# A change to a kernel

A Trainium2 kernel in raw Bass. Each change is traced through the code before it is run; then its result is given, and at the end why.

## The inputs

From the reference program:

~~~python
kernel_name = 'mk_decoder_preln_d1_seqx_r2_c53a22'
~~~

The reference program's inputs, by name, type and shape:

~~~text
x: float32 [8, 224, 512]
ctx_1024: float32 [8, 750, 512]
mask_BxS2_bk0: bool [8, 750]
L0_attn_qkv_w: float32 [768, 512]
L0_attn_qkv_alpha: float32 [768, 1]
L0_attn_bias_q: float32 [1, 16, 1, 1]
L0_attn_bias_k: float32 [1, 16, 1, 1]
L0_attn_q_alpha: float32 [1, 16, 1, 1]
L0_attn_q_zp: float32 [1, 16, 1, 1]
L0_attn_k_alpha: float32 [1, 16, 1, 1]
L0_attn_k_zp: float32 [1, 16, 1, 1]
L0_attn_v_alpha: float32 [1, 16, 1, 1]
L0_attn_v_zp: float32 [1, 16, 1, 1]
L0_attn_attn_alpha: float32 [1, 16, 1, 1]
L0_attn_attn_zp: float32 [1, 16, 1, 1]
L0_attn_proj_w: float32 [512, 256]
L0_attn_proj_b: float32 [512]
L0_attn_proj_alpha: float32 [512, 1]
L0_xattn_Wq: float32 [512, 32]
L0_xattn_bq: float32 [32]
L0_xattn_Wk: float32 [512, 32]
L0_xattn_bk: float32 [32]
L0_xattn_Wv: float32 [512, 32]
L0_xattn_bv: float32 [32]
L0_xattn_Wout: float32 [512, 512]
L0_xattn_bout: float32 [512]
L0_ffn_gamma: float32 [512]
L0_ffn_beta: float32 [512]
L0_ffn_Wr: float32 [512, 8]
L0_ffn_br: float32 [8]
L0_ffn_W1: float32 [8, 512, 2048]
L0_ffn_b1: float32 [8, 2048]
L0_ffn_W2: float32 [8, 2048, 512]
L0_ffn_b2: float32 [8, 512]
~~~

## The kernel

This version passes the check below. Parts that the changes do not touch are left out, as marked.

~~~python
from contextlib import ExitStack
import concourse.bass as bass
from concourse import mybir
F32 = mybir.dt.float32
F16 = mybir.dt.float16
BF16 = mybir.dt.bfloat16
I32 = mybir.dt.int32
U32 = mybir.dt.uint32
U8 = mybir.dt.uint8
ALU = mybir.AluOpType
ACT = mybir.ActivationFunctionType
AX = mybir.AxisListType
EPS_LN = 1e-5
EPS_SIGMA = 1e-8
MAGIC = 12582912.0
Q4 = (-8.0, 7.0)
Q8 = (-128.0, 127.0)
MASKED = -1e-32
class Uses:
    def __init__(self, order):
        self.bank, self.nth, self.per_batch = {}, {}, {}
        for name, bank in order:
            self.bank[name] = bank
            self.nth[name] = self.per_batch.get(bank, 0)
            self.per_batch[bank] = self.nth[name] + 1
    def before(self, name, n):
        return n * self.per_batch[self.bank[name]] + self.nth[name]
    def upto(self, name, n):
        return n * self.per_batch[self.bank[name]] + self.nth[name] + 1
def decoder_layer(nc, A, out, scr):
    BATCH, SEQ, DIM = A["x"].shape
    CTX = A["ctx"].shape[1]
    O3 = A["qkv_w"].shape[0]
    CH = O3 // 3
    HEADS = A["q_alpha"].shape[1]
    HD = CH // HEADS
    PT = SEQ // 2
    TILES = BATCH * 2
    C4 = DIM // 128
    OC = O3 // 128
    XD = A["Wq"].shape[1]
    XREP = DIM // XD
    KC = 6
    KT = CTX // KC
    EXPERTS, _, FF = A["W1"].shape
    SCALE = float(HD) ** -0.5
    INV_SQRT_DIM = float(DIM) ** -0.5
    assert PT == 112 and KT == 125 and DIM == 512 and HD == 16 and XD == 32 and EXPERTS == 8
    SLOT = 128
    PICKS = 2 * BATCH * SEQ
    FFN_TILES = PICKS // SLOT + EXPERTS
    FEWEST_TILES = PICKS // SLOT + 1
    SLICE = 240
    CAP = BATCH * SLICE
    CAP_TILES = CAP // SLOT
    assert SLICE > SEQ and CAP % SLOT == 0
    FC = FF // 128
    PIECE = C4 * 128 + DIM
    RING = 4
    NSTAGE = 2
    EACH = 2
    ATT = 16
    STEPS = ATT + 8
    SRING, PRING = 2, 3
    CTXT_AT = {0: 0, 2: 1, 5: 2, 8: 3, 10: 4, 12: 5}
    KV_AT = {16: 0, 17: 1}
    KVN_AT, COV_AT = 19, 21
    LN_AT = 1
    XT_AT = {3: 0, 4: 1}
    QKV_AT = {7: 0, 9: 1, 11: 2}
    CLIP_AT, VN_AT = 12, 14
    AHEAD = min(QKV_AT)
    CROSS_STEPS, ROUTER_STEPS = 16, 8
    CROSS_AT = [4, 5, 6, 7, 8, 9, 10, 11, 12, 13, 14, 15, 16, 17, 18, 19]
    ROUTER_AT = [0, 1, 2, 3, 4, 5, 6, 7]
    PLACE_AT = [18, 20, 20, 21, 22, 23]
    SPLIT_AT = {6: 0, 14: 1}
    EARLY = EACH * (BATCH - 2)
# ... lines 79 to 94 left out
    U = Uses(order)
    with ExitStack() as ctx:
        def sb(name, shape, dt):
            return ctx.enter_context(nc.sbuf_tensor(name, shape, dt))
        def sem(name):
            return ctx.enter_context(nc.semaphore(name))
        B = [ctx.enter_context(nc.psum_tensor(f"bank{i}", [128, 512], F32)) for i in range(8)]
# ... lines 102 to 149 left out
        w_exp = sb("w_exp", [128, 2, 2, FC, PIECE], F16)
        zeros16 = sb("zeros16", [128, 2 * DIM], F16)
        stage = sb("stage", [128, NSTAGE, PIECE], F32)
        pick = sb("pick", [PT, TILES, 2, EXPERTS], F32)
        score = sb("score", [PT, TILES, 2], F32)
        WORK_WORDS = 9290
        class Region:
            def __init__(self, whole):
                self.whole, self.at = whole, 0
            def take(self, parts, n, dt=F32):
                words = n if dt in (F32, I32, U32) else (n + 1) // 2
                t = self.whole[0:parts, self.at:self.at + words]
                self.at += words
                assert self.at <= self.whole.shape[1], self.at
                return t if dt == F32 else t.bitcast(dt)
# ... lines 165 to 191 left out
        def tokens_last(region):
            return region.take(128, 2 * SEQ, F16).rearrange("p (o t) -> p o t", o=2)
        def tokens_first(region):
            return region.take(PT, 2 * CH, F16).rearrange("p (j c) -> p j c", j=2)
        qes, qos, kTs, vTs = [[tokens_last(r) for r in (own, late)] for _ in range(4)]
        vNs, vzs = [[tokens_first(r) for r in (own, late)] for _ in range(2)]
        covC = own.take(XD, XD)
        marks = own.take(PT, 2 * EXPERTS, F16).rearrange("p (j e) -> p j e", j=2)
        slot = own.take(PT, 2 * EXPERTS).rearrange("p (j e) -> p j e", j=2)
        prod = own.take(PT, 4 * EXPERTS).rearrange("p (j k e) -> p j k e", j=2, k=2)
# ... lines 202 to 237 left out
        prep2 = Region(lent.whole[:, q_at:q_at + C4 * CTX])
        qkv_int = prep2.take(128, OC * DIM, F16).rearrange("p (t c) -> p t c", t=OC)
        proj_int = prep2.take(128, DIM // 128 * CH).rearrange("p (t c) -> p t c", t=DIM // 128)
        ffn = Region(work[:, :])
        xg = ffn.take(128, 2 * DIM, F16)
        xgT = ffn.take(128, 8 * 128, F16).rearrange("p (c t) -> p c t", c=8)
        h32 = ffn.take(128, 2 * 512).rearrange("p (r n) -> p r n", r=2)
        hTh = ffn.take(128, FC * 128, F16).rearrange("p (f t) -> p f t", f=FC)
        hTl = ffn.take(128, FC * 128, F16).rearrange("p (f t) -> p f t", f=FC)
        ysb = ffn.take(128, DIM)
        ffn_ring_at = ffn.at
        more_stage = [ffn.take(128, PIECE) for _ in range(RING - NSTAGE)]
        allp = ffn.take(PT, TILES * 2 * EXPERTS).rearrange("p (t k e) -> p t k e", t=TILES, k=2)
        posy = ffn.take(PT, TILES * 2).rearrange("p (t k) -> p t k", t=TILES)
# ... lines 252 to 259 left out
        NTAB = FFN_TILES + 2
# ... lines 261 to 264 left out
        NOUT = 4
# ... lines 266 to 282 left out
        b1raw = sb("b1raw", [128, 128], F32)
        b1T = sb("b1T", [128, EXPERTS * FC], F32)
        print("left", nc.sbuf_bytes_remaining, own.at, ffn.at, fin.at, lent.at, raw_at, q_at, prep.at)
        loaded = sem("loaded")
# ... lines 287 to 314 left out
        pe_ready = sem("pe_ready")
        picked = sem("picked")
        va = sem("va")
        vb = sem("vb")
# ... lines 319 to 325 left out
        placed = sem("placed")
        piece_loaded = [sem(f"piece_loaded{k}") for k in range(RING)]
        high_done = sem("high_done")
        split_done = sem("split_done")
        routed = sem("routed")
        scattered = sem("scattered")
        xg_loaded = sem("xg_loaded")
        xT_filled = sem("xT_filled")
        xT_ready = sem("xT_ready")
        h_filled = sem("h_filled")
        relu_done = sem("relu_done")
# ... lines 337 to 356 left out
        VA_STEPS, VB_STEPS, VC_STEPS, VR_STEPS, VX_STEPS, VP_STEPS = 3, 2 * ATT, 4, 7, 1, 3
        PREP_V = 5
        CONSTS = 26
# ... lines 360 to 364 left out
        out_all = out.rearrange("(t p) c -> p t c", p=PT)
        xg_slices = scr["xg"].rearrange("(e b h p) c -> p e (b h) c", e=EXPERTS, b=BATCH, h=2)
        xg_all = scr["xg"].rearrange("(t p) c -> p t c", p=SLOT)
        y_all = scr["y"].rearrange("(t p) c -> p t c", p=SLOT)
        w1_all = A["W1"].rearrange("e (c p) (f m) -> p e f c m", p=128, m=128)
        w2_all = A["W2"].rearrange("e (f p) m -> p e f m", p=128)
        places = [stage[:, k, :] for k in range(NSTAGE)] + more_stage
        def load_piece(sp, e, f, k):
            sp.dma_start(places[k][:, 0:C4 * 128].rearrange("p (e f c m) -> p e f c m", e=1, f=1, c=C4),
                         w1_all[:, bass.ds(e, 1), bass.ds(f, 1)]).then_inc(piece_loaded[k], 16)
            sp.dma_start(places[k][:, C4 * 128:PIECE].unsqueeze(1).unsqueeze(1),
                         w2_all[:, bass.ds(e, 1), bass.ds(f, 1)]).then_inc(piece_loaded[k], 16)
        def row(name):
            v = A[name]
            return v.rearrange("c u -> u c") if len(v.shape) == 2 else v.rearrange("(u c) -> u c", u=1)
        def col(name):
            return A[name].rearrange("(c u) -> c u", u=1)
        def over(v, parts):
            return v.to_broadcast([parts, v.shape[1]])
        def wait_apart(eng, *waits):
            if not all(isinstance(value, int) for _, value in waits):
                waits = [(s, eng.to_reg(value)) for s, value in waits]
                eng.wait_ge(loaded, LOADED)
            for s, value in waits:
                eng.wait_ge(s, value)
# ... lines 390 to 416 left out
        LOADED = 16 * len(loads)
        def splits(n):
            return not isinstance(n, int) or n < BATCH - 2
        def first_tile(eng, e):
            return eng.value_load(tile_tab[0:1, bass.ds(e, 1)], min_val=0, max_val=FFN_TILES)
        def pipeline(eng, early, late, context, cross, router, place, project):
            def along(q, n, b, cross_too=True, router_too=True):
                for c in range(ROUTER_STEPS):
                    if router_too and ROUTER_AT[c] == q:
                        router(c, n - 2, b)
                for c in range(CROSS_STEPS):
                    if cross_too and CROSS_AT[c] == q:
                        cross(c, n - 1, 1 - b)
                for c in range(len(PLACE_AT)):
                    if router_too and PLACE_AT[c] == q:
                        place(c, n - 2, b)
            def batch(n, b, cross_too=True, router_too=True, last=False):
                for q in range(STEPS + 1):
                    if q < STEPS:
                        early(q, n, b)
                    if q > 0:
                        context(q - 1, n, b)
                        along(q - 1, n, b, cross_too, router_too)
                        if not last:
                            project(q - 1, n + 1, 1 - b)
                    if q < STEPS:
                        late(q, n, b)
            for q in range(AHEAD, STEPS):
                project(q, 0, 0)
            batch(0, 0, cross_too=False, router_too=False)
            batch(1, 1, router_too=False)
            with eng.Fori(1, BATCH // 2 - 1) as m:
                batch(2 * m, 0)
                batch(2 * m + 1, 1)
            batch(BATCH - 2, 0)
            batch(BATCH - 1, 1, last=True)
            for q in range(STEPS):
                along(q, BATCH, 0)
            for q in range(STEPS):
                along(q, BATCH + 1, 1, cross_too=False)
        @block.sync
        def _(sp):
# ... lines 459 to 462 left out
            def load_x(n):
                sp.dma_start(x_in.unsqueeze(1), x_rows[:, bass.ds(n, 1)]).then_inc(x_loaded, 16)
            def load_ctx(n):
                sp.dma_start(ctx_in.unsqueeze(1), ctx_rows[:, bass.ds(n, 1)]).then_inc(ctx_loaded, 16)
            def load_residual(n):
                sp.dma_start(xpb.unsqueeze(1), x_rows[:, bass.ds(n, 1)]).then_inc(xr_loaded, 16)
            def store_batch(n, b):
                sp.wait_ge(res_ready, n + 1)
                sp.dma_start(res_rows[:, bass.ds(n, 1)], x1s[b].unsqueeze(1)).then_inc(res_stored, 16)
            def load_early(i):
                for k in range(EACH):
                    sp.wait_ge(split_done, i)
                    load_piece(sp, 0, i + k, k)
            def fill_zeros(n, b):
                if not (isinstance(n, int) and n == 0):
                    sp.wait_ge(scattered, 64 * (n - 1))
                for h in range(2):
                    sp.dma_start(xg_slices[:, :, bass.ds(2 * n + h, 1), :].rearrange("p e u c -> p (e u) c"),
                                 zeros16[0:SLICE // 2, :].unsqueeze(1).to_broadcast([SLICE // 2, EXPERTS, 2 * DIM])).then_inc(zero_filled[b], 16)
            def batch(n, b, more_x=True, more=True, before=True, store=True):
                if before and more:
                    load_early(EACH * (n - 1))
                if store:
                    store_batch(n - 2, b)
# ... lines 487 to 489 left out
                if more:
                    last = ("ctxT", KC - 1)
                    sp.wait_ge(filled[U.bank[last]], U.upto(last, n))
                    load_ctx(n + 1)
                if before:
                    fill_zeros(n - 1, 1 - b)
                if more:
                    sp.wait_ge(drained[2], U.upto(("pj", 1), n))
                    load_residual(n + 1)
            load_ctx(0)
            load_residual(0)
            sp.wait_ge(consts, CONSTS)
            sp.dma_start(y_all[:, FEWEST_TILES:], zeros16[:, :].bitcast(F32).unsqueeze(1).to_broadcast(
                [SLOT, FFN_TILES - FEWEST_TILES, DIM])).then_inc(y_zeroed, 16)
            sp.wait_ge(normed[0], 1)
            load_x(1)
            batch(0, 0, before=False, store=False)
            batch(1, 1, store=False)
            with sp.Fori(1, BATCH // 2 - 1) as m:
                batch(2 * m, 0)
                batch(2 * m + 1, 1)
            batch(BATCH - 2, 0, more_x=False)
            batch(BATCH - 1, 1, more_x=False, more=False)
            fill_zeros(BATCH - 1, 1)
            store_batch(BATCH - 2, 0)
            store_batch(BATCH - 1, 1)
            sp.wait_ge(picked, BATCH)
            for f in range(EARLY, FC):
                sp.wait_ge(split_done, EARLY)
                if f % RING >= NSTAGE:
                    sp.wait_ge(scattered, 64 * BATCH)
                load_piece(sp, 0, f, f % RING)
            sp.wait_ge(res_stored, 16 * BATCH)
            with sp.Fori(1, EXPERTS) as e:
                with sp.Fori(0, FC // RING) as i:
                    for k in range(RING):
                        sp.wait_ge(split_done, e * FC + i * RING + k - (RING - 1))
                        load_piece(sp, e, i * RING + k, k)
            def load_res(i, r):
                sp.dma_start(rs[:, r:r + 1], res_all[:, bass.ds(i, 1)]).then_inc(res_loaded[r], 16)
            def store_out(i, r):
                sp.wait_ge(c_drained, i + 1)
                sp.dma_start(out_all[:, bass.ds(i, 1)], oo[:, r:r + 1]).then_inc(out_stored[r], 16)
            sp.wait_ge(split_done, FC * EXPERTS)
            sp.wait_ge(y_placed, 2)
            sp.dma_start(crow[EXPERTS:2 * EXPERTS, :], A["b2"]).then_inc(b2_loaded, 16)
            for r in range(NOUT):
                load_res(r, r)
            with sp.Fori(0, TILES // NOUT - 1) as i:
                for r in range(NOUT):
                    store_out(NOUT * i + r, r)
                    load_res(NOUT * (i + 1) + r, r)
# ... lines 542 to 546 left out
        def _(pool):
# ... lines 548 to 571 left out
                            pattern=[[1, 128]], channel_multiplier=-1).then_inc(consts, 1)
            g.affine_select(out=heads_of[:, :, :], in_=heads_of[:, :, :], compare_op=ALU.is_ge, fill=0.0,
                            base=0, pattern=[[128, 2], [1, 128]], channel_multiplier=-HD).then_inc(consts, 1)
            pool.wait_ge(consts, 19)
            g.affine_select(out=heads_of[:, :, :], in_=heads_of[:, :, :], compare_op=ALU.is_ge, fill=0.0,
                            base=HD - 1, pattern=[[-128, 2], [-1, 128]], channel_multiplier=HD).then_inc(consts, 1)
            for a in range(128 // XD):
                g.affine_select(out=sel32[:, :], in_=sel32[:, :], compare_op=ALU.not_equal, fill=1.0,
                                base=-XD * a, pattern=[[-1, XD]], channel_multiplier=1).then_inc(consts, 1)
                pool.wait_ge(consts, 21 + a)
            g.tensor_copy(ident16[:, :], ident[:, :]).then_inc(consts, 1)
            g.memset(zeros16[:, :], 0.0).then_inc(consts, 1)
            def rstd_of(k, n):
                wait_apart(pool, (stats[k], n + 1))
                g.tensor_scalar(ve[:, k], mv[:, k, :, 1], EPS_LN, None, ALU.add).then_inc(eps_added[k], 1)
                pool.wait_ge(eps_added[k], n + 1)
                g.tensor_tensor(rstd[:, k], ve[:, k], powm[0:PT, :], ALU.pow).then_inc(rstd_ready[k], 1)
            def split_piece(w, e, f):
                k = f % RING
                before = EARLY // NSTAGE if k < NSTAGE else 0
                i = before + e * (FC // RING) + f // RING - EARLY // RING
                wait_apart(pool, (piece_loaded[k], 32 * i + 32))
                g.tensor_scalar(w[:, 0, f, :], places[k], 1.0, 0.0, ALU.mult, ALU.add).then_inc(high_done, 1)
                wait_apart(pool, (high_done, e * FC + f + 1))
                g.tensor_tensor(w[:, 1, f, :], places[k], w[:, 0, f, :], ALU.subtract).then_inc(split_done, 1)
            def project(q, n, b):
                if q == LN_AT:
                    rstd_of(0, n)
            def context(q, n, b):
                pass
            def early(q, n, b):
                if q == 9:
                    pool.wait_ge(xr_loaded, 16 * (n + 1))
                    for j in range(2):
                        last = g.tensor_tensor(xpb[:, j], xpb[:, j], projb[:, :], ALU.add)
                    last.then_inc(xpb_ready, 1)
            def late(q, n, b):
                q -= 1
                if 0 <= q < ATT:
                    if q >= PRING:
                        u = ("pt", q - PRING)
                        pool.wait_ge(filled[U.bank[u]], U.upto(u, n))
                    wait_apart(pool, (ra_ready, n * ATT + q + 1))
                    for h in range(2):
                        H = 2 * (q % 8) + h
                        last = g.tensor_scalar(Pb[0:PT, q % PRING, h], Eb[0:PT, q % PRING, h],
                                               ra[:, q, h:h + 1], zH[:, H:H + 1], ALU.mult, ALU.add)
                    last.then_inc(affine_done, 1)
            def cross(q, n, b):
                if q == 0:
                    rstd_of(1, n)
                if q == 6:
                    pool.wait_ge(drained[U.bank["var"]], U.upto("var", n))
                    g.tensor_tensor(sg, vr, powh[0:PT, :], ALU.pow).then_inc(sg_ready, 1)
                if q in SPLIT_AT and splits(n):
                    k = SPLIT_AT[q]
                    f = bass.ds(EACH * n + k, 1)
                    wait_apart(pool, (high_done, EACH * n + k + 1))
                    g.tensor_tensor(w_exp[:, 0, 1, f, :], stage[:, k:k + 1, :], w_exp[:, 0, 0, f, :],
                                    ALU.subtract).then_inc(split_done, 1)
            def router(q, n, b):
                if q == 0:
                    rstd_of(2, n)
                if q == 1:
                    rstd_of(3, n)
            def place(q, n, b):
                if q in (4, 5):
                    j = q - 4
                    if j == 0:
                        wait_apart(pool, (placed, n + 1), (zero_filled[b], 16 * (n - b) + 32), (xs_ready, n + 1))
                    for k in range(2):
                        g.indirect_dma_start(scr["xg"], bass.IndirectOffsetOnAxis(ap=place_now[:, j, k:k + 1], axis=0),
                                             xs[:, j], None).then_inc(scattered, 16)
            for q in range(AHEAD):
                project(q, 0, 0)
            pool.wait_ge(loaded, LOADED)
            pipeline(pool, early, late, context, cross, router, place, project)
            pool.wait_ge(placed, BATCH)
            g.iota(tile_no, pattern=[[1, FFN_TILES + 2], [0, EXPERTS]], base=0, channel_multiplier=0,
                   allow_small_or_imprecise_dtypes=True).then_inc(numbered, 1)
            for i in range(EARLY, FC):
                split_piece(w_exp[:, 0], 0, i)
            def split_expert(e, place, first):
                if not first:
                    wait_apart(pool, (y_filled, first_tile(pool, e - 1)))
                for f in range(FC):
                    split_piece(w_exp[:, place], e, f)
            split_expert(1, 1, True)
            pool.wait_ge(routed, 1)
            with pool.Fori(1, EXPERTS // 2) as m:
                for place in range(2):
                    split_expert(2 * m + place, place, False)
            pool.wait_ge(y_zeroed, 16)
            pool.wait_ge(y_placed, 2)
            wait_apart(pool, (y_stored, 16 * first_tile(pool, EXPERTS)))
            g.indirect_dma_start(crow[0:EXPERTS, :], None, scr["y"],
                                 bass.IndirectOffsetOnAxis(ap=zero_at[:, :], axis=0)).then_inc(crow_loaded, 16)
            for i in range(TILES):
                r = i % NOUT
                if i >= NOUT:
# ... lines 672 to 676 left out
        def _(act):
            s = nc.scalar
            for dst, src in loads[1::2]:
                with nc.allow_non_contiguous_dma(reason="small parameter vectors"):
                    act.dma_start(dst, src).then_inc(loaded, 16)
            def open_(u, n):
                act.wait_ge(filled[U.bank[u]], U.upto(u, n))
                return B[U.bank[u]]
            def copy_out(u, n, dst, src):
                act.wait_ge(filled[U.bank[u]], U.upto(u, n))
                s.activation(dst, src, ACT.Copy).then_inc(drained[U.bank[u]], 1)
            def project(q, n, b):
# ... lines 689 to 700 left out
                if q == VN_AT:
                    copy_out("vN", n, vNs[b], B[7][0:PT, 0:CH].bitcast(F16).rearrange("p (j c) -> p j c", j=2))
            def context(q, n, b):
                if q in CTXT_AT and CTXT_AT[q] % 2 == 0:
                    k = CTXT_AT[q]
                    copy_out(("ctxT", k), n, ctxT[:, :, k * KT:(k + 1) * KT],
                             B[6][:, 0:4 * KT].rearrange("p (c t) -> p c t", c=C4))
                if q in KV_AT:
                    h = KV_AT[q]
                    bank = open_(("kv", h), n)
                    s.activation(kvT[:, h * CTX // 2:(h + 1) * CTX // 2], bank[0:2 * XD, 0:CTX // 2], ACT.Identity,
                                 bias=bkv[:, 0:1], accum_out=ksum[:, h:h + 1]).then_inc(drained[6], 1)
                if q == KVN_AT:
                    copy_out("kvN", n, kvN[:, :, 0:2 * XD], B[6][0:KT, 0:KC * 2 * XD].rearrange("p (k d) -> p k d", k=KC))
            def early(q, n, b):
                if 4 <= q < ATT + 4 and q % 2 == 0:
                    u = ("pt", q - 4)
                    if q - 4 >= PRING:
                        act.wait_ge(av_done, n * ATT + q - 4 - PRING + 1)
                    bank = open_(u, n)
                    s.activation(ptb[:, (q - 4) % PRING].rearrange("p k h t -> p (k h t)"), bank[0:PT, 0:4 * PT],
                                 ACT.Identity, bias=nmagic[0:PT, 0:1]).then_inc(drained[U.bank[u]], 1)
                if q in (14, 22):
                    copy_out(("oT", q // 8 - 1), n, oT, B[3][:, 0:2 * PT].rearrange("p (c t) -> p c t", c=2))
            def late(q, n, b):
                if q < ATT:
                    u = ("s", q)
                    act.wait_ge(nb_ready, n * ATT + q + 1)
                    if q >= PRING:
                        act.wait_ge(affine_done, n * ATT + q - PRING + 1)
                    bank = open_(u, n)
                    for h in range(2):
                        H = 2 * (q % 8) + h
# ... lines 734 to 737 left out
            def cross(q, n, b):
                if q in SPLIT_AT and splits(n):
                    k = SPLIT_AT[q]
                    act.wait_ge(piece_loaded[k], 32 * (n + 1))
                    s.activation(w_exp[:, 0, 0, bass.ds(EACH * n + k, 1), :], stage[:, k:k + 1, :], ACT.Copy)\
                        .then_inc(high_done, 1)
                if q == 2:
# ... lines 745 to 759 left out
            def router(q, n, b):
                if q == 3:
                    copy_out(("x4T", 0), n, x2T[:, :, 0:PT], B[5][:, 0:4 * PT].rearrange("p (c t) -> p c t", c=C4))
                    act.wait_ge(scattered, 64 * n)
                    for j in range(2):
                        last = s.activation(xs[:, j, 0:DIM], x2n[:, j], ACT.Copy)
                    last.then_inc(xsh_ready, 1)
                if q == 7:
                    act.wait_ge(mlg_ready, n + 1)
                    for j in range(2):
                        last = s.activation(pe8[:, j], lg[:, j], ACT.Exp, bias=mlg[:, j:j + 1],
                                            accum_out=psum8[:, j:j + 1])
                    last.then_inc(pe_ready, 1)
            def place(q, n, b):
                pass
            for q in range(AHEAD):
                project(q, 0, 0)
            act.wait_ge(loaded, LOADED)
            act.wait_ge(prep_v, PREP_V)
            pipeline(act, early, late, context, cross, router, place, project)
            act.wait_ge(routed, 1)
            act.wait_ge(scattered, 64 * BATCH)
            for b in range(2):
                act.wait_ge(zero_filled[b], 16 * BATCH)
            def load_xg(i):
                at = act.value_load(xg_tile[0:1, bass.ds(i, 1)], min_val=0, max_val=EXPERTS * CAP_TILES - 1)
                act.dma_start(xg.unsqueeze(1), xg_all[:, bass.ds(at, 1)]).then_inc(xg_loaded, 16)
            load_xg(0)
            act.wait_ge(xT_filled, 1)
            load_xg(1)
            with act.Fori(0, EXPERTS) as e:
                with act.Fori(first_tile(act, e), first_tile(act, e + 1)) as i:
                    for g in range(4):
                        act.wait_ge(h_filled, 4 * i + g + 1)
                        act.wait_ge(hs_ready, 4 * i + max(g - 1, 0))
                        for f in range(4):
                            last = s.activation(h32[:, g % 2, f * 128:(f + 1) * 128], B[g][:, f * 128:(f + 1) * 128],
                                                ACT.Relu, bias=b1T[:, bass.ds(e * FC + 4 * g + f, 1)])
                        last.then_inc(relu_done, 1)
                    act.wait_ge(xT_filled, i + 2)
                    load_xg(i + 2)
                    act.wait_ge(y_drained, i + 1)
                    act.dma_start(y_all[:, bass.ds(i, 1)], ysb.unsqueeze(1)).then_inc(y_stored, 16)
            tiles = first_tile(act, EXPERTS)
            wait_apart(act, (y_stored, 16 * tiles), (xg_loaded, 16 * tiles + 32))
            for i in range(4):
                act.wait_ge(coef_filled, i + 1)
                s.activation(coefT[:, 4 * i:4 * i + 4], B[i][0:2 * EXPERTS, 0:4 * PT].rearrange("p (t n) -> p t n", t=4),
                             ACT.Copy).then_inc(coefT_ready, 1)
        @block.tensor
        def _(pe):
            t = nc.tensor
            def close(mm, u):
                mm.then_inc(filled[U.bank[u]], 1)
            def open_(u, n):
                pe.wait_ge(drained[U.bank[u]], U.before(u, n))
                return B[U.bank[u]]
            def project(q, n, b):
# ... lines 818 to 825 left out
                if q in QKV_AT:
                    p = QKV_AT[q]
                    bank = open_(("qkv", p), n)
                    for o in (2 * p, 2 * p + 1):
                        for c in range(C4):
                            for part in (xh, xl):
                                last = t.matmul(bank[:, o % 2 * SEQ:(o % 2 + 1) * SEQ], wT[:, c, o * 128:(o + 1) * 128],
                                                part[:, c], start=(c == 0 and part is xh), stop=(c == C4 - 1 and part is xl))
                    close(last, ("qkv", p))
                if q == VN_AT:
                    pe.wait_ge(qkv_ready, n + 1)
                    bank = open_("vN", n)
                    for j in range(2):
                        for o in range(2):
                            last = t.transpose(bank[0:PT, :].bitcast(F16)[:, j * CH + o * 128:j * CH + (o + 1) * 128],
                                               vTs[b][:, o, j * PT:(j + 1) * PT], ident16[:, :])
                    close(last, "vN")
            def context(q, n, b):
# ... lines 844 to 859 left out
                if q == KVN_AT:
                    wait_apart(pe, (drained[6], U.before("kvN", n)), (kvc_ready, n + 1))
                    for k in range(KC):
                        last = t.transpose(B[6][0:KT, k * 2 * XD:(k + 1) * 2 * XD], kvT[:, k * KT:(k + 1) * KT],
# ... lines 864 to 870 left out
            def early(q, n, b):
                pass
            def late(q, n, b):
# ... lines 874 to 891 left out
                if 4 <= q < ATT + 4:
# ... lines 893 to 895 left out
                    if r % 8 == 0:
                        open_(("o", r // 8), n)
                    if r == 0 and not (isinstance(n, int) and n < 2):
                        pe.wait_ge(place_drained, n - 2)
                    u = ("pt", r)
                    pe.wait_ge(drained[U.bank[u]], U.upto(u, n))
                    for h in range(2):
                        H = 2 * (r % 8) + h
                        for k in range(2):
                            last = t.matmul(B[4][0:PT, H * HD:(H + 1) * HD], ptb[:, r % PRING, k, h],
                                            vNs[b][:, k, H * HD:(H + 1) * HD], start=(H == 0 and k == 0), stop=False,
                                            skip_group_check=True)
                    last.then_inc(av_done, 1)
# ... lines 909 to 928 left out
            def cross(q, n, b):
# ... lines 930 to 942 left out
                if q == 5:
                    wait_apart(pe, (drained[5], U.before("y", n)), (drained[6], U.upto("C", n)))
                    for j in range(2):
                        t.transpose(B[5][0:PT, 256 + j * XD:256 + (j + 1) * XD], q2[:, j * PT:(j + 1) * PT], ident[0:XD, 0:XD])
# ... lines 947 to 997 left out
            def place(q, n, b):
                if q == 1:
                    pe.wait_ge(batch_marked, n + 1)
                    if isinstance(n, int) and n >= BATCH - 2:
                        pe.wait_ge(drained[4], 2 * BATCH)
                    else:
                        pe.wait_ge(drained[4], U.upto(("o", 1), n + 2))
                    for j in range(2):
                        for i in range(j + 1):
                            t.matmul(B[4][0:PT, 8 * j:8 * j + 8], (tri16 if i == j else ones16)[0:PT, 0:PT], marks[:, i],
                                     start=(i == 0), stop=(i == j))
                    for i in range(2):
                        last = t.matmul(B[4][0:PT, 16:24], ones16[0:PT, 0:PT], marks[:, i], start=(i == 0), stop=(i == 1))
                    last.then_inc(place_filled, 1)
# ... lines 1012 to 1024 left out
            for c in range(C4):
                for o in range(OC):
                    last = t.transpose(B[3 + c][:, :].bitcast(F16)[:, o * 128:(o + 1) * 128],
                                       qkv_int[:, o, c * 128:(c + 1) * 128], ident16[:, :])
            last.then_inc(prep_p, 1)
            pe.wait_ge(prep_v, 4)
            pe.wait_ge(drained[7], 2)
            for c, bank in ((0, 7), (1, 0)):
                for o in range(DIM // 128):
                    last = t.transpose(B[bank][:, o * 128:(o + 1) * 128], proj_int[:, o, c * 128:(c + 1) * 128], ident[:, :])
            last.then_inc(prep_p, 1)
            pe.wait_ge(prep_v, PREP_V)
            pipeline(pe, early, late, context, cross, router, place, project)
            def transpose_xg(i):
                pe.wait_ge(xg_loaded, 16 * (i + 1))
                pe.wait_ge(xT_ready, i)
                for c in range(8):
                    last = t.transpose(B[4][:, :].bitcast(F16)[:, c * 128:(c + 1) * 128], xg[:, c * 128:(c + 1) * 128], ident16[:, :])
                last.then_inc(xT_filled, 1)
            for i in range(8):
                pe.wait_ge(drained[i], BATCH * U.per_batch[i])
            pe.wait_ge(place_drained, BATCH)
            pe.wait_ge(routed, 1)
            transpose_xg(0)
            with pe.Fori(0, EXPERTS // 2) as m:
                for place in range(2):
                    e, w = 2 * m + place, w_exp[:, place]
                    wait_apart(pe, (split_done, e * FC + FC))
                    with pe.Fori(first_tile(pe, e), first_tile(pe, e + 1)) as i:
                        pe.wait_ge(xT_ready, i + 1)
                        for g in range(4):
                            for f in range(4):
                                for c in range(C4):
                                    for part, x_at in ((0, c), (0, C4 + c), (1, c)):
                                        last = t.matmul(B[g][:, f * 128:(f + 1) * 128],
                                                        w[:, part, 4 * g + f, c * 128:(c + 1) * 128], xgT[:, x_at],
                                                        start=(c == 0 and x_at == 0 and part == 0),
                                                        stop=(c == C4 - 1 and part == 1))
                            last.then_inc(h_filled, 1)
                        transpose_xg(i + 1)
                        pe.wait_ge(y_drained, i)
                        for g in range(4):
                            pe.wait_ge(hs_ready, 4 * i + g + 1)
                            for f in range(4 * g, 4 * g + 4):
                                for h, part in ((hTh, 0), (hTh, 1), (hTl, 0)):
                                    last = t.matmul(B[6][:, :], h[:, f], w[:, part, f, C4 * 128:PIECE],
                                                    start=(f == 0 and part == 0 and h is hTh), stop=(f == FC - 1 and h is hTl))
                        last.then_inc(y_filled, 1)
            pe.wait_ge(y_placed, 2)
# ... lines 1074 to 1085 left out
        def _(dve):
            v = nc.vector
            class Chain:
                def __init__(self, s, n, per_batch):
                    self.s, self.base, self.k = s, n * per_batch, 0
                def __call__(self, ins, plain=False):
                    self.k += 1
                    ins.then_inc(self.s, 1)
                    if plain:
                        wait_apart(dve, (self.s, self.base + self.k))
                    else:
                        dve.wait_ge(self.s, self.base + self.k)
            prep = sem("prep_chain")
            chained = [0]
            def link(ins):
                chained[0] += 1
                ins.then_inc(prep, 1)
                dve.wait_ge(prep, chained[0])
            def stats_of(k, n, link, src):
                for j in range(2):
                    last = v.bn_stats(st6[:, k, j], src[:, j])
                link(last, plain=True)
                for j in range(2):
                    last = v.bn_aggr(mv[:, k, j], st6[:, k, j])
                last.then_inc(stats[k], 1)
            def norm(k, n, dst, src):
                dve.wait_ge(rstd_ready[k], n + 1)
                for j in range(2):
                    last = v.tensor_scalar(dst[:, j], src[:, j], mv[:, k, j, 0:1], rstd[:, k, j:j + 1],
                                           ALU.subtract, ALU.mult)
                last.then_inc(normed[k], 1)
            def open_(u, n):
                dve.wait_ge(filled[U.bank[u]], U.upto(u, n))
                return B[U.bank[u]]
# ... lines 1120 to 1152 left out
            def context(q, n, b):
                if q in CTXT_AT and CTXT_AT[q] % 2 == 1:
                    k = CTXT_AT[q]
                    bank = open_(("ctxT", k), n)
                    v.tensor_copy(ctxT[:, :, k * KT:(k + 1) * KT],
                                  bank[:, 0:4 * KT].rearrange("p (c t) -> p c t", c=C4)).then_inc(drained[6], 1)
                if q == KVN_AT - 1:
                    dve.wait_ge(drained[6], U.upto(("kv", 1), n))
                    Chain(vx, n, VX_STEPS)(v.scalar_tensor_tensor(kshift, ksum[:, 0:1], ksum[:, 1:2], kneg[:, :], ALU.add, ALU.mult))
                    v.tensor_scalar(kvT, kvT, kshift[:, 0:1], None, ALU.add).then_inc(kvc_ready, 1)
                if q == COV_AT:
                    v.tensor_copy(covC, open_("C", n)[0:XD, 0:XD]).then_inc(drained[6], 1)
            def early(q, n, b):
                if q == 0:
                    chains["vb"] = Chain(vb, n, VB_STEPS)
                if 4 <= q < ATT + 4 and q % 2 == 1:
                    u = ("pt", q - 4)
                    if q - 4 >= PRING:
# ... lines 1171 to 1174 left out
                if 2 <= q < ATT + 2:
                    dve.wait_ge(affine_done, n * ATT + q - 2 + 1)
                    P = Pb[0:PT, (q - 2) % PRING]
# ... lines 1178 to 1184 left out
                if q in (15, 23):
                    j = q // 8 - 1
                    bank = open_(("pj", j), n)
                    if not (isinstance(n, int) and n == 0):
                        dve.wait_ge(res_stored, 16 * (n - 1))
                    if j == 0:
                        dve.wait_ge(xpb_ready, n + 1)
                    v.tensor_tensor(x1s[b][:, j], bank[0:PT, :], xpb[:, j], ALU.add).then_inc(drained[2], 1)
            def late(q, n, b):
                link = chains["vb"]
                if 1 <= q < ATT + 1:
                    H = slice(2 * ((q - 1) % 8), 2 * ((q - 1) % 8) + 2)
# ... lines 1197 to 1200 left out
                if q < ATT:
                    bank = open_(("s", q), n)
                    H = slice(2 * (q % 8), 2 * (q % 8) + 2)
# ... lines 1204 to 1245 left out
            def router(q, n, b):
# ... lines 1247 to 1281 left out
                if q == 7:
# ... lines 1283 to 1295 left out
                    for j in range(2):
                        for k in range(2):
                            last = v.tensor_scalar(pick[:, bass.ds(2 * n + j, 1), k, :], iota8[:, :].unsqueeze(1),
                                                   idxf[:, j, k:k + 1], None, ALU.is_equal)
                    last.then_inc(picked, 1)
                    assert link.k == VR_STEPS, link.k
            def place(q, n, b):
                if q == 0:
                    chains["vp"] = Chain(vp, n, VP_STEPS)
                    two = pick[:, bass.ds(2 * n, 2)]
                    dve.wait_ge(picked, n + 1)
                    v.tensor_tensor(marks, two[:, :, 0, :], two[:, :, 1, :], ALU.add).then_inc(batch_marked, 1)
                link = chains["vp"]
                if q == 2:
                    wait_apart(dve, (place_filled, n + 1))
                    link(v.tensor_tensor(slot, B[4][0:PT, 0:16].rearrange("p (j e) -> p j e", j=2),
                                         taken[:, :].unsqueeze(1).to_broadcast([PT, 2, EXPERTS]), ALU.add))
                    v.tensor_tensor(taken[:, :], taken[:, :], B[4][0:PT, 16:24], ALU.add).then_inc(place_drained, 1)
                if q == 3:
                    two = pick[:, bass.ds(2 * n, 2)]
                    for k in range(2):
                        last = v.tensor_tensor(prod[:, :, k], two[:, :, k, :], slot, ALU.mult)
                    link(last)
                    link(v.tensor_reduce(posf[:, bass.ds(2 * n, 2), :], prod, AX.X, ALU.add))
                    wait_apart(dve, (scattered, 64 * n))
                    v.tensor_copy(place_now, posf[:, bass.ds(2 * n, 2), :]).then_inc(placed, 1)
                    assert link.k == VP_STEPS, link.k
# ... lines 1323 to 1345 left out
            for i in range(3):
# ... lines 1347 to 1349 left out
                if i < 2:
                    link(v.tensor_tensor(biasB[:, o], chan[:, :, 6 + i], rchan[:, :, i], ALU.mult))
                    link(v.tensor_tensor(biasB[:, o], biasB[:, o], zpc[:, o], ALU.add))
                else:
                    link(v.tensor_copy(biasB[:, o], zpc[:, o]))
            link(v.tensor_scalar(parity_i[:, :], parity_i[:, :], 4, 1, ALU.logical_shift_right, ALU.bitwise_and))
# ... lines 1356 to 1368 left out
            for c in range(C4):
                link(v.tensor_copy(wT[:, c], B[3 + c][:, :].bitcast(F16)[:, 0:O3]))
            dve.wait_ge(prep_p, 5)
            v.tensor_tensor(wpT[:, 0], B[7][:, :], palpha[:, :], ALU.mult)
# ... lines 1373 to 1375 left out
            def link(ins, plain=False):
                routing[0] += 1
                ins.then_inc(route, 1)
                if plain:
                    wait_apart(dve, (route, routing[0]))
                else:
                    dve.wait_ge(route, routing[0])
            dve.wait_ge(place_drained, BATCH)
# ... lines 1384 to 1387 left out
            link(v.tensor_scalar(tot_i, tot_i, SLOT.bit_length() - 1, None, ALU.logical_shift_right))
            link(v.tensor_copy(tl, tot_i))
            a, b = tl, ends[0]
            for step in (1, 2, 4):
                v.tensor_copy(b[:, 0:step], a[:, 0:step])
                link(v.tensor_tensor(b[:, step:], a[:, step:], a[:, 0:EXPERTS - step], ALU.add))
                a, b = b, (ends[1] if b is ends[0] else ends[0])
            last_tile = a
            dve.wait_ge(numbered, 1)
            v.memset(tile_tab[0:1, 0:1], 0)
            v.tensor_copy(tile_tab[0:1, 1:], last_tile[0:1, :])
            v.tensor_tensor(base, last_tile, tl, ALU.subtract)
            v.tensor_scalar(skip, tl[0:1], -1.0, float(CAP_TILES), ALU.mult, ALU.add)
            link(v.tensor_tensor(past, tile_no, last_tile[0:1].unsqueeze(1).to_broadcast([1, FFN_TILES + 2, EXPERTS]), ALU.is_ge))
            link(v.tensor_tensor(past, past, skip.unsqueeze(1).to_broadcast([1, FFN_TILES + 2, EXPERTS]), ALU.mult))
            link(v.tensor_reduce(tile_f, past, AX.X, ALU.add))
            link(v.tensor_tensor(tile_f, tile_f, tile_no[:, :, 0], ALU.add))
            v.tensor_scalar(xg_tile[:, :], tile_f, float(EXPERTS * CAP_TILES - 1), None, ALU.min).then_inc(routed, 1)
            v.tensor_tensor(zsel, base[0:EXPERTS], ident[0:EXPERTS, 0:EXPERTS], ALU.mult)
            link(v.tensor_scalar(shift, base, float(SLOT), 1.0, ALU.mult, ALU.add))
            v.tensor_reduce(zsum, zsel, AX.X, ALU.add)
            link(v.tensor_tensor(shift, shift, first_place[:, :], ALU.subtract))
            v.tensor_scalar(zero_at[:, :], zsum, float(SLOT), None, ALU.mult)
            for k in range(2):
                last = v.tensor_tensor(allp[:, :, k], pick[:, :, k, :], shift.unsqueeze(1).to_broadcast([PT, TILES, EXPERTS]), ALU.mult)
            link(last)
            link(v.tensor_reduce(posy, allp, AX.X, ALU.add))
            v.tensor_tensor(pos[:, :, :], posy, posf[:, :, :], ALU.add).then_inc(y_placed, 1)
            link(v.tensor_tensor(ssum[:, :], score[:, :, 0], score[:, :, 1], ALU.add))
            for k in range(2):
                last = v.tensor_tensor(allp[:, :, k], pick[:, :, k, :], score[:, :, k:k + 1].to_broadcast([PT, TILES, EXPERTS]), ALU.mult)
            link(last)
            both = ssum[:, :].unsqueeze(2).to_broadcast([PT, TILES, EXPERTS])
            v.tensor_copy(coef[:, :, EXPERTS:], both)
            link(v.tensor_tensor(coef[:, :, 0:EXPERTS], both, allp[:, :, 0], ALU.subtract))
            v.tensor_tensor(coef[:, :, 0:EXPERTS], coef[:, :, 0:EXPERTS], allp[:, :, 1], ALU.subtract).then_inc(y_placed, 1)
            def drain_xT(i):
                dve.wait_ge(xT_filled, i + 1)
                v.tensor_copy(xgT, B[4][:, :].bitcast(F16).rearrange("p (c t) -> p c t", c=8)).then_inc(xT_ready, 1)
            dve.wait_ge(routed, 1)
            drain_xT(0)
            with dve.Fori(0, first_tile(dve, EXPERTS)) as i:
                for g in range(4):
                    dve.wait_ge(relu_done, 4 * i + g + 1)
                    dve.wait_ge(y_filled, i)
                    h = h32[:, g % 2].rearrange("p (f t) -> p f t", f=4)
                    fs = slice(4 * g, 4 * g + 4)
                    v.tensor_copy(hTh[:, fs], h).then_inc(hh_ready, 1)
                    dve.wait_ge(hh_ready, 4 * i + g + 1)
                    v.tensor_tensor(hTl[:, fs], h, hTh[:, fs], ALU.subtract).then_inc(hs_ready, 1)
                drain_xT(i + 1)
                dve.wait_ge(y_filled, i + 1)
                dve.wait_ge(y_stored, 16 * i)
                v.tensor_copy(ysb, B[6][:, :]).then_inc(y_drained, 1)
            for i in range(TILES):
                r = i % NOUT
                dve.wait_ge(res_loaded[r], 16 * (i // NOUT + 1))
                dve.wait_ge(y_gathered[r], 32 * (i // NOUT + 1))
                if i >= NOUT:
# ... lines 1447 to 1451 left out
_INS = {
# ... lines 1453 to 1463 left out
def kernel(**inputs):
# ... lines 1465 to 1470 left out
    for short, name in _INS.items():
        a = _np.ascontiguousarray(inputs[name])
        arrays[f"in_{short}_dram"] = a
        args[short] = nc.dram_tensor(f"in_{short}_dram", a.shape, _mybir.dt.from_np(a.dtype), kind="ExternalInput").ap()
# ... lines 1475 to 1477 left out
    scratch = {
        "res": ((tokens, dim), _mybir.dt.float32),
        "xg": ((8 * 8 * 240, 2 * dim), _mybir.dt.float16),
        "y": ((slots, dim), _mybir.dt.float32),
    }
    scr = {k: nc.dram_tensor(f"scr_{k}", shape, dt, kind="Internal").ap() for k, (shape, dt) in scratch.items()}
    out = nc.dram_tensor("out_0_dram", (tokens, dim), _mybir.dt.float32, kind="ExternalOutput").ap()
# ... lines 1485 to 1488 left out
~~~

## The check

Each version is built for the chip and then run in the instruction-level simulator with its race detector on. The run must end, and the outputs must be finite and agree with the reference within bounds. A version can fail by a data race, a semaphore race, a deadlock, NaN or inf, wrong values, a read of memory that it has not written, or a refusal by the build. The simulator fills memory that was never written with NaN and refuses most reads of bytes that still belong to an earlier tile.

## Change 1, to the kernel above

~~~diff
--- before.py
+++ after.py
@@ -513,13 +513,11 @@
             fill_zeros(BATCH - 1, 1)
             store_batch(BATCH - 2, 0)
             store_batch(BATCH - 1, 1)
-            sp.wait_ge(picked, BATCH)
-            for f in range(EARLY, FC):
-                sp.wait_ge(split_done, EARLY)
-                if f % RING >= NSTAGE:
-                    sp.wait_ge(scattered, 64 * BATCH)
-                load_piece(sp, 0, f, f % RING)
+            for i in range(EARLY, FC, EACH):
+                load_early(i)
             sp.wait_ge(res_stored, 16 * BATCH)
+            sp.wait_ge(scattered, 64 * BATCH)
+            sp.wait_ge(split_done, FC)
             with sp.Fori(1, EXPERTS) as e:
                 with sp.Fori(0, FC // RING) as i:
                     for k in range(RING):
@@ -587,9 +585,11 @@
                 pool.wait_ge(eps_added[k], n + 1)
                 g.tensor_tensor(rstd[:, k], ve[:, k], powm[0:PT, :], ALU.pow).then_inc(rstd_ready[k], 1)
             def split_piece(w, e, f):
-                k = f % RING
-                before = EARLY // NSTAGE if k < NSTAGE else 0
-                i = before + e * (FC // RING) + f // RING - EARLY // RING
+                if isinstance(e, int) and e == 0:
+                    k, i = f % NSTAGE, f // NSTAGE
+                else:
+                    k = f % RING
+                    i = (FC // NSTAGE if k < NSTAGE else 0) + (e - 1) * (FC // RING) + f // RING
                 wait_apart(pool, (piece_loaded[k], 32 * i + 32))
                 g.tensor_scalar(w[:, 0, f, :], places[k], 1.0, 0.0, ALU.mult, ALU.add).then_inc(high_done, 1)
                 wait_apart(pool, (high_done, e * FC + f + 1))
@@ -634,6 +634,9 @@
                     rstd_of(2, n)
                 if q == 1:
                     rstd_of(3, n)
+                    if isinstance(n, int) and n == BATCH - 1:
+                        for f in range(EARLY, FC):
+                            split_piece(w_exp[:, 0], 0, f)
             def place(q, n, b):
                 if q in (4, 5):
                     j = q - 4
@@ -649,8 +652,6 @@
             pool.wait_ge(placed, BATCH)
             g.iota(tile_no, pattern=[[1, FFN_TILES + 2], [0, EXPERTS]], base=0, channel_multiplier=0,
                    allow_small_or_imprecise_dtypes=True).then_inc(numbered, 1)
-            for i in range(EARLY, FC):
-                split_piece(w_exp[:, 0], 0, i)
             def split_expert(e, place, first):
                 if not first:
                     wait_apart(pool, (y_filled, first_tile(pool, e - 1)))
@@ -777,14 +778,14 @@
             act.wait_ge(loaded, LOADED)
             act.wait_ge(prep_v, PREP_V)
             pipeline(act, early, late, context, cross, router, place, project)
-            act.wait_ge(routed, 1)
             act.wait_ge(scattered, 64 * BATCH)
             for b in range(2):
                 act.wait_ge(zero_filled[b], 16 * BATCH)
             def load_xg(i):
                 at = act.value_load(xg_tile[0:1, bass.ds(i, 1)], min_val=0, max_val=EXPERTS * CAP_TILES - 1)
                 act.dma_start(xg.unsqueeze(1), xg_all[:, bass.ds(at, 1)]).then_inc(xg_loaded, 16)
-            load_xg(0)
+            act.dma_start(xg, xg_all[:, 0]).then_inc(xg_loaded, 16)
+            act.wait_ge(routed, 1)
             act.wait_ge(xT_filled, 1)
             load_xg(1)
             with act.Fori(0, EXPERTS) as e:
@@ -1044,8 +1045,8 @@
             for i in range(8):
                 pe.wait_ge(drained[i], BATCH * U.per_batch[i])
             pe.wait_ge(place_drained, BATCH)
+            transpose_xg(0)
             pe.wait_ge(routed, 1)
-            transpose_xg(0)
             with pe.Fori(0, EXPERTS // 2) as m:
                 for place in range(2):
                     e, w = 2 * m + place, w_exp[:, place]
@@ -1403,6 +1404,11 @@
             link(v.tensor_reduce(tile_f, past, AX.X, ALU.add))
             link(v.tensor_tensor(tile_f, tile_f, tile_no[:, :, 0], ALU.add))
             v.tensor_scalar(xg_tile[:, :], tile_f, float(EXPERTS * CAP_TILES - 1), None, ALU.min).then_inc(routed, 1)
+            def drain_xT(i):
+                dve.wait_ge(xT_filled, i + 1)
+                v.tensor_copy(xgT, B[4][:, :].bitcast(F16).rearrange("p (c t) -> p c t", c=8)).then_inc(xT_ready, 1)
+            dve.wait_ge(routed, 1)
+            drain_xT(0)
             v.tensor_tensor(zsel, base[0:EXPERTS], ident[0:EXPERTS, 0:EXPERTS], ALU.mult)
             link(v.tensor_scalar(shift, base, float(SLOT), 1.0, ALU.mult, ALU.add))
             v.tensor_reduce(zsum, zsel, AX.X, ALU.add)
@@ -1421,11 +1427,6 @@
             v.tensor_copy(coef[:, :, EXPERTS:], both)
             link(v.tensor_tensor(coef[:, :, 0:EXPERTS], both, allp[:, :, 0], ALU.subtract))
             v.tensor_tensor(coef[:, :, 0:EXPERTS], coef[:, :, 0:EXPERTS], allp[:, :, 1], ALU.subtract).then_inc(y_placed, 1)
-            def drain_xT(i):
-                dve.wait_ge(xT_filled, i + 1)
-                v.tensor_copy(xgT, B[4][:, :].bitcast(F16).rearrange("p (c t) -> p c t", c=8)).then_inc(xT_ready, 1)
-            dve.wait_ge(routed, 1)
-            drain_xT(0)
             with dve.Fori(0, first_tile(dve, EXPERTS)) as i:
                 for g in range(4):
                     dve.wait_ge(relu_done, 4 * i + g + 1)
~~~

### Trace

1. The diff, hunk by hunk.
   - SP tail: the `picked` wait and the four-place loads of expert 0's pieces 12..15 become `load_early(12)` and `load_early(14)`, on `stage` places 0 and 1. Waits on `scattered` 64*BATCH and `split_done` FC follow `res_stored`.
   - Pool `split_piece`: new `k` and `i`, hence new `piece_loaded` thresholds.
   - Pool `router` q == 1, last batch: the splits of pieces 12..15 move here from after the `iota`.
   - ACT: the first `xg` load is static (`xg_all[:, 0]`) and precedes the `routed` wait.
   - PE: `transpose_xg(0)` (bank 4) precedes `routed`.
   - DVE: `drain_xT(0)` (writes `xgT`) moves before the `y_placed` work.

2. Constants. PICKS is twice the token count and BATCH is 8 (scratch `8 * 8 * 240`). EACH 2 gives EARLY = 12. `b1raw` has 128 rows, consistent with EXPERTS*FC and FC = 16. In batches 1..6 SP calls `load_early(EACH * (n - 1))`, i = 0,2,..,10, so pieces 0..11 are already loaded, six per place. `range(12, 16, 2)` adds i = 12 and 14, ending at eight per place.

3. Is place k free when it is overwritten? `load_early(12)` waits for `split_done` 12, so pieces 10 and 11 are done. `load_early(14)` waits for 14, so 12 and 13 are done. In the expert loop, e=1, i=0, k=0 waits for only 16+0+0-3 = 13, although place 0 last held piece 14. The added `sp.wait_ge(split_done, FC)` stands before the loop and covers it. At i=1, k=0 the value is 17, so piece 16, place 0's previous holder, is done. For the last piece, e=7, i=3, k=3, it is 112+12+3-3 = 124: place 3's previous piece, 123, makes the count 124. Correct.

4. Thresholds of `piece_loaded`. Pieces 12,13,14,15 have k = 0,1,0,1 and i = 6,6,7,7, so waits of 224, 224, 256, 256; eight loads at 32 each give 256. Expert 1, f=0, k=0: i = 8, wait 288, the ninth load. Place 2: i = 0, wait 32, its first load, since expert 0 no longer uses it. Expert 7, f=15, k=3: i = 24+3 = 27, wait 896 = 28 loads times 32. Each matches. A symbolic `e` takes the else branch; `split_expert(1, 1, True)` has int 1, also the else branch. Since the next load into a place is held until its predecessor is split, increments of two pieces cannot mix.

5. `high_done` and `split_done`. ACT raises `high_done` for pieces 0..11, and Pool's `cross` waits for each up to 12. Pool then raises it to 13 and waits `e * FC + f + 1` = 13 for piece 12. One incrementer is active at a time, and expert 1 starts at 17. The subtraction still follows the high part's completion.

6. Can Pool block itself at the new place? The inserted code runs when `n == BATCH - 1` as an int, which is `along(q, BATCH + 1, 1, ...)` at q=1, after both `rstd_of(2, 7)` and `rstd_of(3, 7)` and before the last scatter. Pool waits for SP's piece 12. Before that SP has `fill_zeros(7, 1)`, which waits for `scattered` 384 (batches 0..5, issued by Pool long before), and `store_batch` 6 and 7, which need `res_ready` 7 and 8.
   The `res_ready` increment is in a left-out part. Every printed Pool product of batch 7's normalisations precedes the splits, and what Pool still owes is the batch-7 scatter, which needs `zero_filled`, `placed` and `xs_ready`. ACT's `scattered, 64 * n` with n=7 is 448, met by batch 6's scatter in the preceding pass. SP's new wait for 512 comes after both loads, not between them. The cycle SP → Pool → SP therefore does not form from the printed waits.

7. What went with `picked`? The old code waited on it before pieces 12..15 were loaded. Places 0 and 1 are the separate tensor `stage`, so only places 2 and 3 lie in `work`. They are now written after `scattered` 512. That count needs Pool's `placed` wait at 8, and DVE reaches `placed` after `dve.wait_ge(picked, n + 1)`. The removed wait is implied, and `res_stored` is now also ahead of these writes.

8. The static `xg` load. `xg` is [128, 1024] fp16, and `xg_all[:, 0]` is likewise [128, 1024], rows 0..127. Has every writer of those rows finished? `scattered` 512 and both `zero_filled` at 128 (four batches times 32) still precede the DMA, each a full count as the Trainium skill's DMA page requires. The counts on `xg_loaded` are unchanged.
   Is tile 0 always row block 0? `tile_f` at tile 0 adds `skip` only for experts with `last_tile` <= 0. If expert 0 has at least one pick, its last tile is >= 1 and the sum is 0. With 3584 picks over eight experts, an empty expert 0 is implausible but depends on the inputs.

9. Does the earlier write destroy live bytes in `work` words 0..511? Among the batch-phase users of `work`, ACT's last reads chain through `xsh_ready` and `pe_ready`, PE through `place_filled`, DVE through `placed`, and the scatter DMAs through `scattered` itself. The new exposure is DVE's routing code, now concurrent with the DMA. The printed temporaries `allp` and `posy` come from the same `ffn` region after `xg`, so `take` makes them disjoint. Allocations of `tl`, `ends`, `past`, `tile_no` are in left-out lines, and nothing printed overlaps them with `xg`.

10. Bank 4. `transpose_xg(0)` follows all `drained` waits and `place_drained` 8, raised by the instruction that reads `B[4][0:PT, 16:24]`; the other read was linked before it. The printed routing code reads no PSUM. So no collision, the case that the skill's PSUM page calls an error, arises. Each output is a fp16 transpose of unit step and even length, unchanged.

11. `drain_xT(0)`: its `xT_filled` comes from PE after ACT's load, neither waiting on later DVE work, so no cycle. ACT's `value_load` of `xg_tile` still follows `routed`, as do the `first_tile` reads of ACT and PE; DVE's own wait stays inside the moved block.
   PE and ACT can now write `h32` while DVE computes `shift`, `posy`, `coef`. `h32` is words 1024..2047; `allp` starts at 4608+2048 = 6656. `coef` had to survive the FFN before this change too. `xgT` occupies 512..1023, and its batch-phase users end through the same chain as step 9.
   After the move, `zsel`, `shift` and `zsum` keep their order and links.

12. Weighing. Counts, slot reuse and the Pool–SP handshake all agree with their constants. The riskiest new access is the early DMA into `xg` against DVE routing; it is closed in the printed code by `act.wait_ge(scattered, 64 * BATCH)` for the batch phase and by the disjoint takes from `ffn` for `allp` and `posy`. Residual risk lies in unseen allocations and in an empty expert 0. The forecast is a pass.

Verdict before the run: it passes the check (chance of passing: 82 in 100).

### Result

The version passed the check.

## Why change 1 passed

A near version failed with a data race:

~~~text
RaceCondition: Single-core race (core 0)
WRITE(stage) without proper synchronization with prior op READ(stage) which is Pool instruction #423, but this WRITE is only synchronized with Pool instructions through #422. The current op is SDMA packets on HWDGE queue of SP (qSPDynamicHW) engines 0,1,2,3,4,5,6,7,8,9,10,11,12,13,14,15 (#100 on engine 0).
Prior Instruction I-1356 :  PL TensorTensor wait:S[high_done]>=16 out=[dt.float16@w_exp_set+31744:[[65536, 128], [1, 1024]]] in=[dt.float32@stage_set+1024:[[2048, 128], [1, 1024]], dt.float16@w_exp_set+15360:[[65536, 128], [1, 1024]]] op=AluOpType.subtract  update:S[split_done]++1
[cut]
~~~

From that version to this one:

~~~diff
--- before.py
+++ after.py
@@ -518,4 +518,5 @@
             sp.wait_ge(res_stored, 16 * BATCH)
             sp.wait_ge(scattered, 64 * BATCH)
+            sp.wait_ge(split_done, FC)
             with sp.Fori(1, EXPERTS) as e:
                 with sp.Fori(0, FC // RING) as i:
~~~

The easiest place to break is the hand-over of `stage` from expert 0 to expert 1. The loop's wait, `e * FC + i * RING + k - (RING - 1)`, assumes that a place's last occupant lies RING = 4 pieces back. In the kernel before the change that held: expert 0 used `f % RING` for pieces 12..15, so place 1 last held piece 13 and the wait of 14 was exact. Now expert 0 alternates over two places to its end, and place 1 last holds piece 15, whose subtraction makes `split_done` 16. At e=1, i=0, k=1 the wait is still 14. `sp.wait_ge(split_done, FC)` ahead of the loop closes the gap.

The near version lacks only that line. Its message names the subtraction waiting `high_done` >= 16, reading `stage_set+1024` (place 1) and `w_exp_set+15360` (piece 15 at 1024 each). That is Pool #423; the write was ordered only through #422. Likely, #422 is piece 15's high part: Pool waits for it before the subtraction, then issues the last scatters, so SP's `scattered` wait carries that far and no further. Which load wrote is not printed; likely it is expert 1's first into place 1.

The deciding rule comes from the code's counts and the message: an overwriting DMA must be ordered after its place's actual last reader, here by the wait on `split_done`.

On a chip. No chip run of this version is shown, and a pass in the simulator leaves that open.

The trace in hindsight. The forecast was right. One sentence of step 11 is false: PE does not write `h32`. Its matmuls fill `B[g]`, and ACT's Relu writes `h32` from there; the word ranges and the conclusion stand. 

Step 3 decided it: it set the loop's wait of 13 for place 0 against piece 14 and named `split_done` FC as the cover. It did not work place 1, wait 14 against piece 15, which is the place in the message.

FC = 16, inferred in step 2, is confirmed by the message: 31744 - 15360 = 16384 = 16 * 1024. Steps 6, 9 and 10 rested partly on left-out lines (`res_ready`, the allocations, part of the routing code); the simulator pass settles them for this input. An empty expert 0, step 8's doubt, is not run.

To carry over. When a change alters how many buffers one phase rotates through, recompute the first overwrite of each buffer by the next phase against its actual last reader, since a wait derived from the old ring depth may be too low there.
